# A change to a kernel

A Trainium2 kernel in raw Bass. Each change is traced through the code before it is run; then its result is given, and at the end why.

## The inputs

The reference program's inputs, by name, type and shape:

~~~text
x: float32 [8, 112, 256]
ctx_1024: float32 [8, 375, 256]
mask_BxS2_ff1: float32 [8, 375]
L0_xattn_Wq: float32 [256, 256]
L0_xattn_bq: float32 [256]
L0_xattn_Wk: float32 [256, 256]
L0_xattn_bk: float32 [256]
L0_xattn_Wv: float32 [256, 256]
L0_xattn_bv: float32 [256]
L0_xattn_Wo: float32 [256, 256]
L0_xattn_bo: float32 [256]
L0_ffn_Wg: float32 [256, 8]
L0_ffn_W1: float32 [8, 256, 1024]
L0_ffn_b1: float32 [8, 1024]
L0_ffn_W2: float32 [8, 1024, 256]
L0_ffn_b2: float32 [8, 256]
L1_xattn_Wq: float32 [256, 256]
L1_xattn_bq: float32 [256]
L1_xattn_Wk: float32 [256, 256]
L1_xattn_bk: float32 [256]
L1_xattn_Wv: float32 [256, 256]
L1_xattn_bv: float32 [256]
L1_ffn_W1: float32 [1024, 256]
L1_ffn_b1: float32 [1024]
L1_ffn_W2: float32 [256, 1024]
L1_ffn_b2: float32 [256]
L1_ffn_scale: float32 []
~~~

## The kernel

This version passes the check below. Parts that the changes do not touch are left out, as marked.

~~~python
from contextlib import ExitStack
import numpy as np
import concourse.bass as bass
from concourse import mybir
ALU = mybir.AluOpType
ACT = mybir.ActivationFunctionType
F32 = mybir.dt.float32
BF16 = mybir.dt.bfloat16
I32 = mybir.dt.int32
AX = mybir.AxisListType
P = 128
NB, S, D = 8, 112, 256
S2, KC = 375, 125
NKC = S2 // KC
DT = D // P
H, DK = 16, 16
E, F = 8, 1024
FT = F // P
CAP = NB * S // E
T = NB * S
EPS = 1e-5
PAIRS = 4
GROUPS = H // PAIRS
VW = DK + 1
RING = 4
SLOTS = 7
SCORE_STEPS = 3
SCORE_AT = {0: 0, 2: 1, 4: 2}
MAX_AT = {1: 0, 3: 1, 5: 2, 6: 3}
WEIGHTED_AT = {1: 0, 3: 1, 5: 2}
TILES = 8
PIPE = {
# ... lines 33 to 40 left out
FIRST_K = 1
QW, QCHUNKS, FIRST_Q = 2 * S, NB // 2, 1
Q_SLOTS = {2: "QX", 3: "QP"}
POOL_J = 1
GATHER_AHEAD = 3
AT_STEPS = NB + 5
FFN_AT = 9
NPAIR = NB // 2
def first_of(i):
    j = i - FFN_AT
    if j == 0:
        return 0
    return (j + 1) // 2 if j > 0 and j % 2 and (j + 1) // 2 < NPAIR else None
def second_of(i):
    return i - FFN_AT - 1 if 0 <= i - FFN_AT - 1 < NB else None
CTX_FILL = {"C2": 1, "C3": 1, "C4": 4, "C5": 1, "C6": 2}
CTX_BEFORE_EXPERTS = 10
def steps():
    for i in range(-1, NB + 2):
        for u in range(SLOTS):
            yield i, u
def blocks_of(step):
    return [divmod(2 * step + x, NKC) for x in range(2)]
def extras(i, u):
    for stage, behind in PIPE[u]:
        first = FIRST_K if stage[0] == "K" else 0
        if first <= i - behind < NB:
            yield stage, i - behind
    if u in Q_SLOTS and i >= 0 and i % 2 == 0 and i // 2 + 1 < QCHUNKS:
        yield Q_SLOTS[u], i // 2 + 1
def combined_in(i):
    return {0: (1, 2), 4: (6, 7)}.get(i, (i + 2,) if i < 4 else ())
def norm_orders():
    moments = [(n, b) for n in (1, 2) for b in range(NB)] + [(3, 0)]
    rows = [(n, b) for n in (1, 2) for b in range(NB)]
    for i in range(AT_STEPS):
        moments += [(3, b) for b in combined_in(i)]
        rows += [(4, i - 5)] * (i >= 5)
        rows += [(3, i)] * (i < NB)
        moments += [(4, i - 4)] * (0 <= i - 4 < NB)
    return ({k: n + 1 for n, k in enumerate(moments)}, {k: n + 1 for n, k in enumerate(rows)})
MOMENTS, ROWS_DONE = norm_orders()
def build(nc, A):
    out = A["out"]
    with ExitStack() as ctx:
        def sb(name, shape, dt=F32):
            return ctx.enter_context(nc.sbuf_tensor(name, shape, dt))
        def sem(name):
            return ctx.enter_context(nc.semaphore(name))
        xg_dram = nc.dram_tensor("expert_in_dram", (2 * T, D), F32).ap()
        even_dram = nc.dram_tensor("even_rows_dram", (NB, 4, D), F32).ap()
        u_dram = nc.dram_tensor("x_by_odd_rows_dram", (NPAIR, 4, 2 * S), F32).ap()
        eo_dram = nc.dram_tensor("expert_out_dram", (T, D), F32).ap()
        ctxT = sb("ctxT", [P, DT, NB * S2])
        xres = sb("xres", [S, NB, D])
        xn = sb("xn", [S, NB, D])
        xT = sb("xT", [P, DT, T])
# ... lines 98 to 112 left out
        heads = sb("heads", [P, 3 * DT * S2 + DT * 2 * T + 2 * PAIRS * 4 * S])
        at = [0]
        def cut(region, n):
            a = at[0]
            at[0] += n
            assert at[0] <= region.shape[1], (at[0], region.shape)
            return region[:, a:a + n]
# ... lines 120 to 122 left out
        at[0] = 0
        w_at1 = cut(heads, 2 * DT * D).rearrange("p (w k e) -> p w k e", w=2, k=DT)
        bq_wide = cut(heads, DT * S).rearrange("p (k s) -> p k s", k=DT)
        w1f = cut(heads, DT * F).rearrange("p (k f) -> p k f", k=DT)
        w2f = cut(heads, FT * D).rearrange("p (f o) -> p f o", f=FT)
        hid = [cut(heads, FT * S).rearrange("p (f s) -> p f s", f=FT) for _ in range(2)]
        w2b0 = cut(heads, FT * D).rearrange("p (f o) -> p f o", f=FT)
        wv_at1 = w_in[:, 0]
        vones = [sb(f"vones{n}", [P, NKC, H, VW]) for n in range(2)]
        ctxU = sb("ctxU", [P, 4 * S])
# ... lines 133 to 161 left out
        late = ring[:, :, :].rearrange("p a n -> p (a n)")
        at[0] = 0
# ... lines 164 to 172 left out
        pT1 = [cut(late, NKC * S).rearrange("p (c s) -> p c s", c=NKC) for _ in range(2)]
        sm1 = cut(late, 4 * NB).rearrange("p (b j) -> p b j", j=4)
        gT = [cut(late, FT * 2 * S).rearrange("p (f s) -> p f s", f=FT) for _ in range(2)]
        at_late = at[0]
        at[0] = 0
        ctx_flat = ctxT[:, :, :].rearrange("p k t -> p (k t)")
        w2b1 = cut(ctx_flat, FT * D).rearrange("p (f o) -> p f o", f=FT)
        at[0] = at_late
        def w2_part(w, m, j):
            return w.rearrange("p (r m) (j o) -> p m j r o", m=DT, j=4)[:, m, j]
        w2b = [w2b0, w2b1]
        uT = [cut(late, 2 * S) for _ in range(2)]
        ubc = [cut(late, 4 * 2 * S).rearrange("p (j s) -> p j s", j=4) for _ in range(2)]
        even2 = [cut(late, 4 * D).rearrange("p (j d) -> p j d", j=4) for _ in range(2)]
        odd = [cut(late, DT * 4).rearrange("p (k j) -> p k j", k=DT) for _ in range(2)]
        outs = [cut(late, D) for _ in range(2)]
        scale_t = sb("scale_t", [P, 1])
        ps = ctx.enter_context(nc.psum_tensor("ps", [P, 8, 512], F32))
        def bank(n):
            return ps[:, n, :]
        SPARE = (5, 6, 7)
        filled = [sem(f"bank{n}_filled") for n in range(8)] + [sem("tiles_filled")]
        drained = [sem(f"bank{n}_drained") for n in range(8)] + [sem("tiles_drained")]
        fills, drains = [0] * 9, [0] * 9
        place = {}
        def filled_at(key):
            n, c, _ = place[key]
            return filled[n], c
        def drained_at(key):
            n, _, c = place[key]
            return drained[n], c
        ld = {n: sem(f"loaded_{n}") for n in
              ("wq", "wk", "wv", "wo", "bias", "wg", "b1", "rows",
               "at1w", "at1rows", "ffnw", "mask", "ffnb1", "scale")}
# ... lines 207 to 215 left out
        xn_ready = sem("normalised_ready")
# ... lines 217 to 220 left out
        pv_units = sem("pv_units_done")
# ... lines 222 to 237 left out
        even_written = [sem(f"even_rows_written{n}") for n in range(2)]
        u_ready = sem("x_by_odd_rows_ready")
        u_written = [sem(f"x_by_odd_rows_written{n}") for n in range(2)]
        ld_u = [sem(f"x_by_odd_rows_loaded{n}") for n in range(2)]
        odd_ready = sem("odd_rows_ready")
        ld_even2 = [sem(f"even_rows_for_w2_loaded{n}") for n in range(2)]
        pre_ready = sem("first_layer_sums_ready")
        w2_ready = sem("w2_of_batch_ready")
        w2_pool_ready = sem("w2_of_batch_ready_by_gpsimd")
        gelu_ready = sem("gelu_ready")
        stored = [sem(f"out_stored{n}") for n in range(2)]
        dve = sem("dve_step")
# ... lines 250 to 253 left out
        def _(pe):
            def open_bank(key, n, fill=1):
                if drains[n]:
                    pe.wait_ge(drained[n], drains[n])
                fills[n] += fill
                drains[n] += 1
                place[key] = (n, fills[n], drains[n])
                return bank(n)
            def read(key):
                pe.wait_ge(*drained_at(key))
            ring_bank = [0]
            def next_bank(banks):
                ring_bank[0] += 1
                return banks[ring_bank[0] % len(banks)]
            def transpose_x(key, b, n):
                o = open_bank((key, b), n)[:, 0:DT * S].rearrange("p (k s) -> p k s", k=DT)
                for k in range(DT):
                    mm = pe.transpose(o[:, k, :], xn[:, b, k * P:(k + 1) * P], ident[0:S, 0:S])
                mm.then_inc(filled[n], 1)
            def project_k(b, ms):
                pe.wait_ge(ld_ctx[b], 16)
                for m in ms:
                    n = next_bank(SPARE)
                    o = open_bank(("K", b, m), n)
                    for k in range(DT):
                        mm = pe.matmul(o[:, 0:S2], w_in[:, 1, k, m * P:(m + 1) * P],
                                       ctxT[:, k, b * S2:(b + 1) * S2], start=k == 0, stop=k == DT - 1)
                    mm.then_inc(filled[n], 1)
            def turn_x(c):
                pe.wait_ge(xn_ready, 2 * (c + 1))
                for b in (2 * c, 2 * c + 1):
                    transpose_x("XT1", b, next_bank(SPARE))
            def project_q(c):
                for b in (2 * c, 2 * c + 1):
                    read(("XT1", b))
                for m in range(DT):
                    n = next_bank(SPARE)
                    o = open_bank(("Q", c, m), n)
                    for k in range(DT):
                        mm = pe.matmul(o[:, 0:QW], w_in[:, 0, k, m * P:(m + 1) * P],
                                       xT[:, k, c * QW:(c + 1) * QW], start=k == 0, stop=k == DT - 1)
                    mm.then_inc(filled[n], 1)
            def values(b, c):
                n = next_bank(SPARE)
                o = open_bank(("V", b, c), n)
                for k in range(DT):
                    mm = pe.matmul(o[0:KC, 0:D], ctxT[:, k, b * S2 + c * KC:b * S2 + (c + 1) * KC],
                                   w_in[:, 2, k, :], start=k == 0, stop=k == DT - 1)
                mm.then_inc(filled[n], 1)
            def open_tiles(key):
                if drains[TILES]:
                    pe.wait_ge(drained[TILES], drains[TILES])
                fills[TILES] += 1
                drains[TILES] += 1
                place[key] = (TILES, fills[TILES], drains[TILES])
# ... lines 309 to 316 left out
            def row_max(b, g):
                m, a = divmod(g, 2)
                read(("K", b, m))
                read(("Q", b // 2, m))
                open_tiles(("MX", b, g))
                for j in range(PAIRS):
                    rows = slice(32 * j, 32 * j + 32)
                    mm = pe.matmul(bank(j)[0:S, 0:S2], qz[rows, m, a, b * S:(b + 1) * S], kt[b % 3][rows, m, :],
                                   start=True, stop=True)
                mm.then_inc(filled[TILES], 1)
# ... lines 327 to 445 left out
            def expert_rows(e):
                n = 6 + e % 2
                pe.wait_ge(xe_loaded[e // 4], 16)
                transpose_x("XE", e, n)
# ... lines 450 to 461 left out
            def expert_down(e):
                n = 4 + e % 2
                read(("UP", e, 0))
                read(("UP", e, 1))
                o = open_bank(("DN", e), n)
                for ft in range(FT):
                    mm = pe.matmul(o[0:S, 0:D], hid[e % 2][:, ft, :], w2e[e % RING][:, ft, :],
                                   start=ft == 0, stop=ft == FT - 1)
                mm.then_inc(filled[n], 1)
# ... lines 471 to 499 left out
            def attend(stage, b):
                s = b % 2
                if stage == 0:
                    pe.wait_ge(xn_ready, ROWS_DONE[3, b])
                    transpose_x("XT3", b, 0)
                elif stage == 1:
                    if b == 0:
                        read("WQK")
                        read("WQKB")
                    read(("XT3", b))
                    o = open_bank(("QK", b), 1)
                    for m in range(DT):
                        for k in range(DT):
                            pe.matmul(o[:, m * S:(m + 1) * S], wqk[:, k, m * P:(m + 1) * P],
                                      xT[:, k, b * S:(b + 1) * S], start=k == 0, stop=k == DT - 1)
                    for k in range(DT):
                        mm = pe.matmul(o[0:S, 2 * S:2 * S + 1], xT[:, k, b * S:(b + 1) * S],
                                       qk_bias[:, DT + k:DT + k + 1], start=k == 0, stop=k == DT - 1)
                    mm.then_inc(filled[1], 1)
                elif stage == 2:
                    read(("QK", b))
                    o = open_bank(("S1", b), 2 + s)
                    for k in range(DT):
                        mm = pe.matmul(o[0:S, 0:S2], qkT[s][:, k, :], ctxT[:, k, b * S2:(b + 1) * S2],
                                       start=k == 0, stop=k == DT - 1)
                    mm.then_inc(filled[2 + s], 1)
                elif stage == 3:
                    pe.wait_ge(exp_ready, b + 1)
                    o = open_bank(("PT", b), 4)
                    for c in range(NKC):
                        mm = pe.transpose(o[0:KC, c * S:(c + 1) * S], pr[s][0:S, c * KC:(c + 1) * KC],
                                          ident[0:S, 0:S])
                    mm.then_inc(filled[4], 1)
                elif stage == 4:
                    read(("PT", b))
                    for c in range(NKC):
                        read(("CV", NKC * b + c))
                    o = open_bank(("O1", b), 6)
                    for c in range(NKC):
                        mm = pe.matmul(o[0:S, 0:D], pT1[s][0:KC, c, :], ctxV[0:KC, NKC * b + c, :],
                                       start=c == 0, stop=c == NKC - 1)
                    mm.then_inc(filled[6], 1)
                elif stage == 5:
                    pe.wait_ge(xn_ready, ROWS_DONE[4, b])
                    transpose_x("XT4", b, 7)
            def by_odd_rows(p):
                for b in (2 * p, 2 * p + 1):
                    read(("XT4", b))
                n = 5
                o = open_bank(("U", p), n)
                for x, b in enumerate((2 * p, 2 * p + 1)):
                    for k in range(DT):
                        mm = pe.matmul(o[0:4, x * S:(x + 1) * S], xT[:, k, b * S + 2:b * S + 10:2],
                                       xT[:, k, b * S:(b + 1) * S], start=k == 0, stop=k == DT - 1)
                mm.then_inc(filled[n], 1)
            def first_layer(p):
                if p == 0:
                    pe.wait_ge(ld["ffnw"], 32)
                for b in (2 * p, 2 * p + 1):
                    read(("XT4", b))
                for n in range(4):
                    o = open_bank(("F1", p, n), n)
                    for f in range(2):
                        ft = 2 * n + f
                        for k in range(DT):
                            mm = pe.matmul(o[:, f * 2 * S:(f + 1) * 2 * S], w1f[:, k, ft * P:(ft + 1) * P],
                                           xT[:, k, 2 * p * S:2 * (p + 1) * S], start=k == 0, stop=k == DT - 1)
                    mm.then_inc(filled[n], 1)
            def second_layer(b):
                p, x = divmod(b, 2)
                pe.wait_ge(gelu_ready, FT * (p + 1))
                pe.wait_ge(w2_ready, b + 1)
                pe.wait_ge(w2_pool_ready, b + 1)
                n = 4 + x
                o = open_bank(("F2", b), n)
                for ft in range(FT):
                    mm = pe.matmul(o[0:S, 0:D], gT[p % 2][:, ft, x * S:(x + 1) * S], w2b[x][:, ft, :],
                                   start=ft == 0, stop=ft == FT - 1)
                mm.then_inc(filled[n], 1)
            for i in range(FFN_AT + NB + 1):
                for stage in (4, 2, 3, 1, 0):
                    if 0 <= i - stage < NB:
                        attend(stage, i - stage)
                if first_of(i) is not None:
                    first_layer(first_of(i))
                if second_of(i) is not None:
                    second_layer(second_of(i))
                if 0 <= i - 5 < NB:
                    attend(5, i - 5)
                if 0 <= i - 7 < NB and i % 2:
                    by_odd_rows((i - 7) // 2)
        @block.scalar
        def _(act):
            n_act = [0]
            def step(ins):
                n_act[0] += 1
                ins.then_inc(acts, 1)
                act.wait_ge(acts, n_act[0])
            def full(key):
                n = place[key][0]
                act.wait_ge(*filled_at(key))
                return None if n == TILES else bank(n), drained[n]
            act.dma_start(w_in[:, 1, :, :], A["L0_xattn_Wk"].rearrange("(k p) n -> p k n", p=P)).then_inc(ld["wk"], 16)
# ... lines 603 to 606 left out
            act.dma_start(wg[:, :, :], A["L0_ffn_Wg"].rearrange("(k p) n -> p k n", p=P)).then_inc(ld["wg"], 16)
            act.dma_start(browL0[:, :], A["L0_xattn_bo"].partition_broadcast(S)).then_inc(ld["rows"], 16)
            act.dma_start(b1col[:, :, :], A["L0_ffn_b1"]).then_inc(ld["b1"], 16)
            act.dma_start(fb1col[:, :], A["L1_ffn_b1"]).then_inc(ld["ffnb1"], 16)
            def copy_xT(key, b):
                o, free = full((key, b))
                act.activation(xT[:, :, b * S:(b + 1) * S], o[:, 0:DT * S].rearrange("p (k s) -> p k s", k=DT),
                               ACT.Copy).then_inc(free, 1)
            def place_k(b, ms):
                if b >= 3:
                    act.wait_ge(*filled_at(("ST", b - 3, SCORE_STEPS - 1)))
                for m in ms:
                    o, free = full(("K", b, m))
                    act.activation(kt[b % 3][:, m, :], o[:, 0:S2], ACT.Identity, bias=bcol[:, 1, m:m + 1])\
                       .then_inc(free, 1)
            def place_q(c):
                for m in range(DT):
                    o, free = full(("Q", c, m))
                    for a in range(2):
                        ins = act.activation(qz[:, m, a, c * QW:(c + 1) * QW], o[:, 0:QW], ACT.Identity,
                                             bias=bq_par[:, m, a:a + 1], scale=parity[:, a:a + 1])
                    ins.then_inc(free, 1)
            def copy_chunk(c):
                for b in (2 * c, 2 * c + 1):
                    copy_xT("XT1", b)
            def copy_v(b, c):
                if c == 0 and b >= 2:
                    act.wait_ge(pv_units, SCORE_STEPS * (b - 1))
                o, free = full(("V", b, c))
                act.activation(vones[b % 2][0:KC, c, :, 0:DK],
                               o[0:KC, 0:D].rearrange("p (h w) -> p h w", h=H), ACT.Copy).then_inc(free, 1)
# ... lines 638 to 643 left out
            def exps(b, step):
                w = SCORE_STEPS * b + step
                o, free = full(("ST", b, step))
                if w >= 2:
                    act.wait_ge(pv_units, w - 1)
                act.activation(pT[w % 2][0:KC, :, :], ps[0:KC, 0:PAIRS, 0:2 * QW], ACT.Exp, scale=DK ** -0.5)\
                   .then_inc(free, 1)
# ... lines 651 to 683 left out
            def copy_context_values(n):
                for _ in range(n):
                    t = chunks_done[0]
                    chunks_done[0] += 1
                    o, free = full(("CV", t))
                    act.activation(ctxV[0:KC, t, :], o[0:KC, 0:D], ACT.Copy).then_inc(free, 1)
# ... lines 690 to 697 left out
            def hidden(e):
                if e >= 2:
                    act.wait_ge(*filled_at(("DN", e - 2)))
                o, free = full(("UP", e, 0))
                for f in range(4):
                    ins = act.activation(hid[e % 2][:, f, :], o[:, f * S:(f + 1) * S], ACT.Relu,
                                         bias=b1col[:, e, f:f + 1])
                ins.then_inc(free, 1)
# ... lines 706 to 713 left out
            def attend(stage, b):
                s = b % 2
                if stage == 0:
                    copy_xT("XT3", b)
                elif stage == 1:
                    if b == 0:
                        act.wait_ge(*drained_at("WQKB"))
                    if b >= 2:
                        act.wait_ge(*drained_at(("S1", b - 2)))
                    o, free = full(("QK", b))
                    act.activation(tq[s][0:S, :], o[0:S, 2 * S:2 * S + 1], ACT.Identity, bias=bqbk[0:S, :])
                    for m in range(DT):
                        ins = act.activation(qkT[s][:, m, :], o[:, m * S:(m + 1) * S], ACT.Identity,
                                             bias=qk_bias[:, m:m + 1])
                    ins.then_inc(free, 1)
                elif stage == 2:
                    act.wait_ge(at_ready, b + 1)
                    if b >= 2:
                        act.wait_ge(*filled_at(("PT", b - 2)))
                    act.activation(pr[s][0:S, :], sc[s][0:S, :], ACT.Exp, bias=sm1[0:S, b, 1:2],
                                   scale=DK ** -0.5, accum_out=sm1[0:S, b, 2:3]).then_inc(exp_ready, 1)
                elif stage == 3:
                    o, free = full(("PT", b))
                    if b >= 2:
                        act.wait_ge(*filled_at(("O1", b - 2)))
                    act.activation(pT1[s][0:KC, :, :], o[0:KC, 0:NKC * S].rearrange("p (c s) -> p c s", c=NKC),
                                   ACT.Copy).then_inc(free, 1)
                elif stage == 5:
                    copy_xT("XT4", b)
            def place_u(p):
                if p == 0:
                    act.wait_ge(ld["scale"], 16)
                if p >= 2:
                    act.wait_ge(u_written[p % 2], 16 * (p // 2))
                o, free = full(("U", p))
                act.activation(uT[p % 2][0:4, :], o[0:4, 0:2 * S], ACT.Copy, scale=scale_t[0:4, :]).then_inc(free, 1)
            def gelu(p):
                if p == 0:
                    act.wait_ge(ld["ffnb1"], 16)
                for ft in range(FT):
                    if ft % 2 == 0:
                        act.wait_ge(pre_ready, 4 * p + ft // 2 + 1)
                    act.activation(gT[p % 2][:, ft, :], gT[p % 2][:, ft, :], ACT.Gelu, bias=fb1col[:, ft:ft + 1])\
                       .then_inc(gelu_ready, 1)
            o, free = full("WQK")
            act.activation(wqk[:, :, :], o[:, 0:DT * D].rearrange("p (k e) -> p k e", k=DT), ACT.Copy)\
               .then_inc(free, 1)
            o, free = full("WQKB")
            act.activation(qk_bias[:, :], o[:, 0:2 * DT], ACT.Copy)
            act.activation(bqbk[0:S, :], o[0:S, 2 * DT:2 * DT + 1], ACT.Copy).then_inc(free, 1)
            copy_context_values(NB * NKC - chunks_done[0])
            for i in range(FFN_AT + NB + 1):
                for stage in (3, 1, 2, 0):
                    if 0 <= i - stage < NB:
                        attend(stage, i - stage)
                if 0 <= i - 5 < NB:
                    attend(5, i - 5)
                if 0 <= i - 7 < NB and i % 2:
                    place_u((i - 7) // 2)
                if first_of(i) is not None:
                    gelu(first_of(i))
        @block.vector
        def _(v):
            n_dve = [0]
            def step(ins):
                n_dve[0] += 1
                ins.then_inc(dve, 1)
                v.wait_ge(dve, n_dve[0])
            def full(key):
                n = place[key][0]
                v.wait_ge(*filled_at(key))
                return None if n == TILES else bank(n), drained[n]
            def drained_by_me(key):
                v.wait_ge(*drained_at(key))
            def moments(b):
                step(v.bn_stats(stats[:, b, :], xres[:, b, :]))
                step(v.bn_aggr(mv[:, b, :], stats[:, b, :]))
                v.tensor_scalar(veps[:, b:b + 1], mv[:, b, 1:2], EPS, None, ALU.add).then_inc(var_ready, 1)
            def normalise(norm, b):
                v.wait_ge(rstd_ready, MOMENTS[norm, b])
                v.tensor_scalar(xn[:, b, :], xres[:, b, :], mv[:, b, 0:1], rstd[:, b:b + 1],
                                ALU.subtract, ALU.mult).then_inc(xn_ready, 1)
# ... lines 796 to 817 left out
            def row_max(b, g):
                _, free = full(("MX", b, g))
                v.tensor_reduce(mneg[:, b % 2, PAIRS * g:PAIRS * (g + 1)], ps[0:S, 0:PAIRS, 0:S2], AX.X, ALU.max,
                                negate=True).then_inc(free, 1)
# ... lines 822 to 891 left out
            v.wait_ge(ld["b1"], 16)
            v.wait_ge(*filled_at(("ST", NB - 1, SCORE_STEPS - 1)))
            v.tensor_copy(bq_wide[:, :, :], bcol[:, 2, :].unsqueeze(2).broadcast_to([P, DT, S]))\
             .then_inc(bq_ready, 1)
            def finish(e):
                o, free = full(("DN", e))
                v.wait_ge(ld_b2[e % 2], 16 * (e // 2 + 1))
                if e >= 2:
                    v.wait_ge(eo_stored[e % 2], 16 * (e // 2))
                v.tensor_tensor(eo[e % 2][:, :], o[0:S, 0:D], b2row[e % 2][:, :], ALU.add).then_inc(free, 1)
            for e in range(E):
                if e >= 2:
                    v.wait_ge(*filled_at(("DN", e - 2)))
                o, free = full(("UP", e, 1))
                for f in range(4):
                    ins = v.tensor_scalar(hid[e % 2][:, 4 + f, :], o[:, f * S:(f + 1) * S],
                                          b1col[:, e, 4 + f:5 + f], 0.0, ALU.add, ALU.max)
                ins.then_inc(free, 1)
                if e:
                    finish(e - 1)
            finish(E - 1)
            def combine(b):
                v.wait_ge(got_rows[b], 16)
                step(v.scalar_tensor_tensor(xres[:, b, :], xn[:, b, :], gate[:, b:b + 1], xres[:, b, :],
                                            ALU.mult, ALU.add))
                moments(b)
            def attend(stage, b):
                s = b % 2
                if stage == 2:
                    o, free = full(("S1", b))
                    v.wait_ge(mask_ready, b + 1)
                    if b >= 2:
                        v.wait_ge(exp_ready, b - 1)
                    v.scalar_tensor_tensor(sc[s][0:S, :], o[0:S, 0:S2], tq[s][0:S, :], maskr[0:S, b, :],
                                           ALU.add, ALU.add).then_inc(free, 1)
                    drained_by_me(("S1", b))
                    step(v.tensor_reduce(sm1[0:S, b, 0:1], sc[s][0:S, :], AX.X, ALU.max, negate=True))
                    v.tensor_scalar(sm1[0:S, b, 1:2], sm1[0:S, b, 0:1], DK ** -0.5, None, ALU.mult)\
                     .then_inc(at_ready, 1)
                elif stage == 4:
                    v.wait_ge(exp_ready, b + 1)
                    step(v.reciprocal(sm1[0:S, b, 3:4], sm1[0:S, b, 2:3]))
                    o, free = full(("O1", b))
                    v.wait_ge(xbv_ready, b + 1)
                    v.scalar_tensor_tensor(xres[:, b, :], o[0:S, 0:D], sm1[0:S, b, 3:4], xres[:, b, :],
                                           ALU.mult, ALU.add).then_inc(free, 1)
                    drained_by_me(("O1", b))
                    moments(b)
            def add_rank_one_to_sums(p):
                s = p % 2
                if p >= 2:
                    v.wait_ge(*filled_at(("F2", 2 * p - 3)))
                v.wait_ge(ld_u[s], 16 * (p // 2 + 1))
                for n in range(4):
                    o, free = full(("F1", p, n))
                    for f in range(2):
                        for x in range(2):
                            even = (2 * p + x) * S + 1 + 2 * n
                            ins = v.scalar_tensor_tensor(gT[s][:, 2 * n + f, x * S:(x + 1) * S],
                                                         ubc[s][:, n, x * S:(x + 1) * S], xT[:, f, even:even + 1],
                                                         o[:, (2 * f + x) * S:(2 * f + x + 1) * S], ALU.mult, ALU.add)
                    ins.then_inc(free, 1)
                    drained_by_me(("F1", p, n))
                    v.sem_inc(pre_ready, 1)
            def second_weights(b):
                s = b % 2
                if b == 0:
                    v.wait_ge(ld["scale"], 16)
                    v.wait_ge(ld["ffnw"], 32)
                if b >= 2:
                    v.wait_ge(w2_pool_ready, b - 1)
                drained_by_me(("XT4", b))
                step(v.tensor_scalar(odd[s][:, :, :], xT[:, :, b * S + 10:b * S + 18:2], scale_t[:, :], None, ALU.mult))
                v.sem_inc(odd_ready, 1)
                if b >= 2:
                    v.wait_ge(*filled_at(("F2", b - 2)))
                v.wait_ge(ld_even2[s], 16 * (b // 2 + 1))
                for m in range(DT):
                    for j in range(4 - POOL_J):
                        ins = v.scalar_tensor_tensor(w2_part(w2b[s], m, j),
                                                     even2[s][:, j, :].rearrange("p (o r) -> p r o", r=4),
                                                     odd[s][:, m, j:j + 1], w2_part(w2f, m, j), ALU.mult, ALU.add)
                ins.then_inc(w2_ready, 1)
            def finish_ffn(b):
                o, free = full(("F2", b))
                v.wait_ge(xb2_ready, b + 1)
                if b >= 2:
                    v.wait_ge(stored[b % 2], 16 * (b // 2))
                v.tensor_tensor(outs[b % 2][0:S, :], o[0:S, 0:D], xres[:, b, :], ALU.add).then_inc(free, 1)
            combine(0)
            for i in range(FFN_AT + NB + 1):
                if 0 <= i - 5 < NB:
                    normalise(4, i - 5)
                if i < NB:
# ... lines 986 to 989 left out
                    if 0 <= i - stage < NB:
                        attend(stage, i - stage)
                if first_of(i) is not None:
                    add_rank_one_to_sums(first_of(i))
                if 0 <= i - FFN_AT < NB:
                    second_weights(i - FFN_AT)
                if second_of(i) is not None:
                    finish_ffn(second_of(i))
        @block.gpsimd
        def _(g):
            n_pool = [0]
            def step(ins):
                n_pool[0] += 1
                ins.then_inc(pools, 1)
                g.wait_ge(pools, n_pool[0])
            def root(norm, b):
                g.wait_ge(var_ready, MOMENTS[norm, b])
                g.tensor_tensor(rstd[:, b:b + 1], veps[:, b:b + 1], neghalf[:, b:b + 1], ALU.pow)\
                 .then_inc(rstd_ready, 1)
            def diagonal(ap, base, pattern, cm):
                step(g.affine_select(out=ap, in_=ap, compare_op=ALU.not_equal, fill=1.0, base=base,
                                     pattern=pattern, channel_multiplier=cm))
# ... lines 1012 to 1052 left out
            def plus(b, r, s):
                g.tensor_tensor(xres[:, b, :], xres[:, b, :], browL1[:, r, :], ALU.add).then_inc(s, 1)
            for i in range(NB + GATHER_AHEAD):
                if i < NB:
# ... lines 1057 to 1063 left out
                if GATHER_AHEAD + 2 <= i < GATHER_AHEAD + 7:
                    g.wait_ge(xn_ready, ROWS_DONE[3, i - GATHER_AHEAD - 2])
                    plus(i - GATHER_AHEAD - 2, 0, xbv_ready)
            def add_rank_one(b):
                s = b % 2
                g.wait_ge(odd_ready, b + 1)
                if b >= 2:
                    g.wait_ge(*filled_at(("F2", b - 2)))
                g.wait_ge(ld_even2[s], 16 * (b // 2 + 1))
                parts = [(m, j) for m in range(DT) for j in range(4 - POOL_J, 4)]
                for m, j in parts:
                    ins = g.tensor_scalar(w2_part(w2b[s], m, j), even2[s][:, j, :].rearrange("p (o r) -> p r o", r=4),
                                          odd[s][:, m, j:j + 1], None, ALU.mult)
                step(ins)
                for m, j in parts:
                    ins = g.tensor_tensor(w2_part(w2b[s], m, j), w2_part(w2b[s], m, j), w2_part(w2f, m, j), ALU.add)
                ins.then_inc(w2_pool_ready, 1)
            for i in range(FFN_AT + NB + 1):
                if 5 <= i < NB:
                    g.wait_ge(xn_ready, ROWS_DONE[3, i])
                    plus(i, 0, xbv_ready)
                if 0 <= i - 4 < NB:
                    root(4, i - 4)
                if 0 <= i - 5 < NB:
                    g.wait_ge(xn_ready, ROWS_DONE[4, i - 5])
                    plus(i - 5, 1, xb2_ready)
                if 0 <= i - FFN_AT < NB:
                    add_rank_one(i - FFN_AT)
        @block.sync
        def _(sp):
            def wait_filled(key):
                sp.wait_ge(*filled_at(key))
            def kp_of(name, **kw):
                return A[name].rearrange("(k p) n -> p k n", p=P)
            def load_ctx(b):
                sp.dma_start(ctxT[:, :, b * S2:(b + 1) * S2],
                             A["ctxT"].rearrange("(k p) t -> p k t", p=P)[:, :, b * S2:(b + 1) * S2])\
                  .then_inc(ld_ctx[b], 16)
            def load_expert(e, parts=(0, 1)):
                n = e % RING
                if 0 in parts:
                    sp.dma_start(w1e[n], A["L0_ffn_W1"][e].rearrange("(k p) f -> p k f", p=P))\
                      .then_inc(ld_ring[n], 16)
                if 1 in parts:
                    sp.dma_start(w2e[n], A["L0_ffn_W2"][e].rearrange("(f p) o -> p f o", p=P))\
                      .then_inc(ld_ring[n], 16)
            def load_b2(e):
                sp.dma_start(b2row[e % 2][:, :], A["L0_ffn_b2"][e].partition_broadcast(S)).then_inc(ld_b2[e % 2], 16)
# ... lines 1112 to 1134 left out
            for half in range(2):
                sp.dma_start(xn[:, 4 * half:4 * half + 4, :],
                             xg_dram[0:T].rearrange("(e c) d -> c e d", e=E)[:, 4 * half:4 * half + 4, :])\
                  .then_inc(xe_loaded[half], 16)
            sp.dma_start(w1f, A["L1_ffn_W1"].rearrange("(k p) f -> p k f", p=P)).then_inc(ld["ffnw"], 16)
            sp.dma_start(w2f, A["L1_ffn_W2"].rearrange("(f p) o -> p f o", p=P)).then_inc(ld["ffnw"], 16)
            for e in range(E):
                wait_filled(("DN", e))
                if e + RING < E:
                    load_expert(e + RING)
                if e == E - RING:
                    sp.dma_start(maskr[0:S, :, :].rearrange("p b k -> p (b k)"),
                                 A["mask"].partition_broadcast(S)).then_inc(ld["mask"], 16)
                sp.wait_ge(*drained_at(("DN", e)))
                if e + 2 < E:
                    load_b2(e + 2)
                sp.dma_start(eo_dram[e * CAP:(e + 1) * CAP, :], eo[e % 2][:, :]).then_inc(eo_stored[e % 2], 16)
            def spread_even_rows(b):
                s = b % 2
                sp.wait_ge(xn_ready, ROWS_DONE[4, b])
                sp.dma_start(even_dram[b], xn[9:17:2, b, :]).then_inc(even_written[s], 16)
                sp.wait_ge(even_written[s], 16 * (b // 2 + 1))
                if b >= 2:
                    sp.wait_ge(w2_ready, b - 1)
                    sp.wait_ge(w2_pool_ready, b - 1)
                sp.dma_start(even2[s].rearrange("p j d -> p (j d)"),
                             even_dram[b].rearrange("j d -> (j d)").partition_broadcast(P)).then_inc(ld_even2[s], 16)
            def spread_u(p):
                s = p % 2
                sp.wait_ge(*drained_at(("U", p)))
                sp.dma_start(u_dram[p], uT[s][0:4, :]).then_inc(u_written[s], 16)
                sp.wait_ge(u_written[s], 16 * (p // 2 + 1))
                if p >= 2:
                    sp.wait_ge(pre_ready, 4 * (p - 1))
                sp.dma_start(ubc[s].rearrange("p j s -> p (j s)"),
                             u_dram[p].rearrange("j s -> (j s)").partition_broadcast(P)).then_inc(ld_u[s], 16)
            def store(b):
                sp.wait_ge(*drained_at(("F2", b)))
                sp.dma_start(out[b], outs[b % 2][0:S, :]).then_inc(stored[b % 2], 16)
            spread_even_rows(0)
            spread_even_rows(1)
            spread_u(0)
            for b in range(NB + 1):
                if b % 2 == 0 and b // 2 + 1 < NPAIR:
                    spread_u(b // 2 + 1)
                if b + 2 < NB:
                    spread_even_rows(b + 2)
                if b >= 1:
                    store(b - 1)
            for n in range(2):
                sp.wait_ge(stored[n], 16 * NB // 2)
BIAS_COLUMNS = ("L0_xattn_bq", "L0_xattn_bk", "L1_xattn_bq", "L1_xattn_bk", "L0_xattn_bv")
BY_HEAD = ("L0_xattn_bq", "L0_xattn_bk")
HEAD_ROWS = np.arange(D).reshape(DT, 2, PAIRS, DK).transpose(0, 2, 1, 3).reshape(-1)
_INS = {
# ... lines 1190 to 1214 left out
def kernel(**inputs):
# ... lines 1216 to 1222 left out
    for name, lay in _INS.items():
        a = _np.ascontiguousarray(lay(given))
        arrays[f"in_{name}"] = a
        aps[name] = nc.dram_tensor(f"in_{name}", a.shape, _mybir.dt.from_np(a.dtype), kind="ExternalInput").ap()
    aps["out"] = nc.dram_tensor("out_dram", (NB, S, D), _mybir.dt.float32, kind="ExternalOutput").ap()
# ... lines 1228 to 1231 left out
~~~

## The check

Each version is built for the chip and then run in the instruction-level simulator with its race detector on. The run must end, and the outputs must be finite and agree with the reference within bounds. A version can fail by a data race, a semaphore race, a deadlock, NaN or inf, wrong values, a read of memory that it has not written, or a refusal by the build. The simulator fills memory that was never written with NaN and refuses most reads of bytes that still belong to an earlier tile.

## Change 1, to the kernel above

~~~diff
--- before.py
+++ after.py
@@ -41,18 +41,19 @@
 FIRST_K = 1
 QW, QCHUNKS, FIRST_Q = 2 * S, NB // 2, 1
 Q_SLOTS = {2: "QX", 3: "QP"}
-POOL_J = 1
 GATHER_AHEAD = 3
 AT_STEPS = NB + 5
 FFN_AT = 9
 NPAIR = NB // 2
+FFN_STEPS = FFN_AT + 8
+QS = 4
+OQ = D // QS
 def first_of(i):
     j = i - FFN_AT
-    if j == 0:
-        return 0
-    return (j + 1) // 2 if j > 0 and j % 2 and (j + 1) // 2 < NPAIR else None
+    return {0: 0, 1: 1, 3: 2, 5: 3}.get(j)
 def second_of(i):
-    return i - FFN_AT - 1 if 0 <= i - FFN_AT - 1 < NB else None
+    j = i - FFN_AT
+    return {2: 0, 4: 1, 6: 2, 7: 3}.get(j)
 CTX_FILL = {"C2": 1, "C3": 1, "C4": 4, "C5": 1, "C6": 2}
 CTX_BEFORE_EXPERTS = 10
 def steps():
@@ -126,7 +127,8 @@
         w1f = cut(heads, DT * F).rearrange("p (k f) -> p k f", k=DT)
         w2f = cut(heads, FT * D).rearrange("p (f o) -> p f o", f=FT)
         hid = [cut(heads, FT * S).rearrange("p (f s) -> p f s", f=FT) for _ in range(2)]
-        w2b0 = cut(heads, FT * D).rearrange("p (f o) -> p f o", f=FT)
+        evenq = cut(heads, NB * D).rearrange("p (b o) -> p b o", b=NB)
+        odd2 = cut(heads, 2 * DT * 32).rearrange("p (n k j) -> p n k j", n=2, k=DT)
         wv_at1 = w_in[:, 0]
         vones = [sb(f"vones{n}", [P, NKC, H, VW]) for n in range(2)]
         ctxU = sb("ctxU", [P, 4 * S])
@@ -173,18 +175,10 @@
         pT1 = [cut(late, NKC * S).rearrange("p (c s) -> p c s", c=NKC) for _ in range(2)]
         sm1 = cut(late, 4 * NB).rearrange("p (b j) -> p b j", j=4)
         gT = [cut(late, FT * 2 * S).rearrange("p (f s) -> p f s", f=FT) for _ in range(2)]
-        at_late = at[0]
-        at[0] = 0
-        ctx_flat = ctxT[:, :, :].rearrange("p k t -> p (k t)")
-        w2b1 = cut(ctx_flat, FT * D).rearrange("p (f o) -> p f o", f=FT)
-        at[0] = at_late
-        def w2_part(w, m, j):
-            return w.rearrange("p (r m) (j o) -> p m j r o", m=DT, j=4)[:, m, j]
-        w2b = [w2b0, w2b1]
+        vT = [cut(late, 2 * S) for _ in range(2)]
+        evp = [cut(late, D) for _ in range(2)]
         uT = [cut(late, 2 * S) for _ in range(2)]
         ubc = [cut(late, 4 * 2 * S).rearrange("p (j s) -> p j s", j=4) for _ in range(2)]
-        even2 = [cut(late, 4 * D).rearrange("p (j d) -> p j d", j=4) for _ in range(2)]
-        odd = [cut(late, DT * 4).rearrange("p (k j) -> p k j", k=DT) for _ in range(2)]
         outs = [cut(late, D) for _ in range(2)]
         scale_t = sb("scale_t", [P, 1])
         ps = ctx.enter_context(nc.psum_tensor("ps", [P, 8, 512], F32))
@@ -239,11 +233,11 @@
         u_ready = sem("x_by_odd_rows_ready")
         u_written = [sem(f"x_by_odd_rows_written{n}") for n in range(2)]
         ld_u = [sem(f"x_by_odd_rows_loaded{n}") for n in range(2)]
+        zeros_ready = sem("even_rows_zeroed")
+        evp_ready = sem("even_rows_permuted")
         odd_ready = sem("odd_rows_ready")
-        ld_even2 = [sem(f"even_rows_for_w2_loaded{n}") for n in range(2)]
+        ld_even = [sem(f"even_rows_loaded{b}") for b in range(NB)]
         pre_ready = sem("first_layer_sums_ready")
-        w2_ready = sem("w2_of_batch_ready")
-        w2_pool_ready = sem("w2_of_batch_ready_by_gpsimd")
         gelu_ready = sem("gelu_ready")
         stored = [sem(f"out_stored{n}") for n in range(2)]
         dve = sem("dve_step")
@@ -565,29 +559,54 @@
                             mm = pe.matmul(o[:, f * 2 * S:(f + 1) * 2 * S], w1f[:, k, ft * P:(ft + 1) * P],
                                            xT[:, k, 2 * p * S:2 * (p + 1) * S], start=k == 0, stop=k == DT - 1)
                     mm.then_inc(filled[n], 1)
+            def by_odd_of_hidden(p):
+                s = p % 2
+                pe.wait_ge(gelu_ready, FT * (p + 1))
+                pe.wait_ge(odd_ready, 2 * (p + 1))
+                n = 6
+                o = open_bank(("LV", p), n)
+                for k in range(DT):
+                    for q in range(QS):
+                        mm = pe.matmul(o[32 * q:32 * q + 32, 0:2 * S], odd2[:, s, k, :], gT[s][:, DT * q + k, :],
+                                       start=k == 0, stop=k == DT - 1, skip_group_check=True)
+                mm.then_inc(filled[n], 1)
             def second_layer(b):
                 p, x = divmod(b, 2)
-                pe.wait_ge(gelu_ready, FT * (p + 1))
-                pe.wait_ge(w2_ready, b + 1)
-                pe.wait_ge(w2_pool_ready, b + 1)
                 n = 4 + x
                 o = open_bank(("F2", b), n)
                 for ft in range(FT):
-                    mm = pe.matmul(o[0:S, 0:D], gT[p % 2][:, ft, x * S:(x + 1) * S], w2b[x][:, ft, :],
-                                   start=ft == 0, stop=ft == FT - 1)
-                mm.then_inc(filled[n], 1)
-            for i in range(FFN_AT + NB + 1):
+                    pe.matmul(o[0:S, 0:D], gT[p % 2][:, ft, x * S:(x + 1) * S], w2f[:, ft, :],
+                              start=ft == 0, stop=False)
+            def second_low_rank(b):
+                p, x = divmod(b, 2)
+                read(("LV", p))
+                pe.wait_ge(ld_even[b], 64)
+                n = place["F2", b][0]
+                pe.matmul(bank(n)[0:S, 0:D], vT[p % 2][:, x * S:(x + 1) * S], evenq[:, b, :],
+                          start=False, stop=True).then_inc(filled[n], 1)
+            for i in range(FFN_STEPS):
                 for stage in (4, 2, 3, 1, 0):
                     if 0 <= i - stage < NB:
                         attend(stage, i - stage)
+                if 0 <= i - 7 < NB and i % 2:
+                    by_odd_rows((i - 7) // 2)
                 if first_of(i) is not None:
                     first_layer(first_of(i))
                 if second_of(i) is not None:
-                    second_layer(second_of(i))
+                    p = second_of(i)
+                    by_odd_of_hidden(p)
+                    if p < NPAIR - 1:
+                        second_layer(2 * p)
+                        second_layer(2 * p + 1)
+                        second_low_rank(2 * p)
+                        second_low_rank(2 * p + 1)
+                    else:
+                        second_layer(2 * p)
+                        second_low_rank(2 * p)
+                        second_layer(2 * p + 1)
+                        second_low_rank(2 * p + 1)
                 if 0 <= i - 5 < NB:
                     attend(5, i - 5)
-                if 0 <= i - 7 < NB and i % 2:
-                    by_odd_rows((i - 7) // 2)
         @block.scalar
         def _(act):
             n_act = [0]
@@ -740,6 +759,11 @@
                                    ACT.Copy).then_inc(free, 1)
                 elif stage == 5:
                     copy_xT("XT4", b)
+                    act.wait_ge(xn_ready, ROWS_DONE[4, b])
+                    if b >= 2:
+                        act.wait_ge(even_written[s], 16 * (b // 2))
+                    act.activation(evp[s][0:32, :].rearrange("p (q i) -> p q i", q=QS),
+                                   xn[0:32, b, :].rearrange("p (i q) -> p q i", q=QS), ACT.Copy).then_inc(evp_ready, 1)
             def place_u(p):
                 if p == 0:
                     act.wait_ge(ld["scale"], 16)
@@ -755,6 +779,11 @@
                         act.wait_ge(pre_ready, 4 * p + ft // 2 + 1)
                     act.activation(gT[p % 2][:, ft, :], gT[p % 2][:, ft, :], ACT.Gelu, bias=fb1col[:, ft:ft + 1])\
                        .then_inc(gelu_ready, 1)
+            def place_v(p):
+                o, free = full(("LV", p))
+                if p >= 2:
+                    act.wait_ge(*filled_at(("F2", 2 * p - 3)))
+                act.activation(vT[p % 2][:, :], o[:, 0:2 * S], ACT.Copy).then_inc(free, 1)
             o, free = full("WQK")
             act.activation(wqk[:, :, :], o[:, 0:DT * D].rearrange("p (k e) -> p k e", k=DT), ACT.Copy)\
                .then_inc(free, 1)
@@ -762,16 +791,18 @@
             act.activation(qk_bias[:, :], o[:, 0:2 * DT], ACT.Copy)
             act.activation(bqbk[0:S, :], o[0:S, 2 * DT:2 * DT + 1], ACT.Copy).then_inc(free, 1)
             copy_context_values(NB * NKC - chunks_done[0])
-            for i in range(FFN_AT + NB + 1):
+            for i in range(FFN_STEPS):
                 for stage in (3, 1, 2, 0):
                     if 0 <= i - stage < NB:
                         attend(stage, i - stage)
-                if 0 <= i - 5 < NB:
-                    attend(5, i - 5)
                 if 0 <= i - 7 < NB and i % 2:
                     place_u((i - 7) // 2)
                 if first_of(i) is not None:
                     gelu(first_of(i))
+                if second_of(i) is not None:
+                    place_v(second_of(i))
+                if 0 <= i - 5 < NB:
+                    attend(5, i - 5)
         @block.vector
         def _(v):
             n_dve = [0]
@@ -893,6 +924,9 @@
             v.wait_ge(*filled_at(("ST", NB - 1, SCORE_STEPS - 1)))
             v.tensor_copy(bq_wide[:, :, :], bcol[:, 2, :].unsqueeze(2).broadcast_to([P, DT, S]))\
              .then_inc(bq_ready, 1)
+            v.wait_ge(pv_units, SCORE_STEPS * NB)
+            v.memset(evenq[:, :, :], 0.0).then_inc(zeros_ready, 1)
+            v.memset(odd2[:, :, :, :], 0.0).then_inc(zeros_ready, 1)
             def finish(e):
                 o, free = full(("DN", e))
                 v.wait_ge(ld_b2[e % 2], 16 * (e // 2 + 1))
@@ -953,25 +987,16 @@
                     ins.then_inc(free, 1)
                     drained_by_me(("F1", p, n))
                     v.sem_inc(pre_ready, 1)
-            def second_weights(b):
-                s = b % 2
+            def odd_rows(b):
+                p, x = divmod(b, 2)
                 if b == 0:
                     v.wait_ge(ld["scale"], 16)
-                    v.wait_ge(ld["ffnw"], 32)
-                if b >= 2:
-                    v.wait_ge(w2_pool_ready, b - 1)
+                    v.wait_ge(zeros_ready, 2)
+                if p >= 2:
+                    v.wait_ge(*filled_at(("LV", p - 2)))
                 drained_by_me(("XT4", b))
-                step(v.tensor_scalar(odd[s][:, :, :], xT[:, :, b * S + 10:b * S + 18:2], scale_t[:, :], None, ALU.mult))
-                v.sem_inc(odd_ready, 1)
-                if b >= 2:
-                    v.wait_ge(*filled_at(("F2", b - 2)))
-                v.wait_ge(ld_even2[s], 16 * (b // 2 + 1))
-                for m in range(DT):
-                    for j in range(4 - POOL_J):
-                        ins = v.scalar_tensor_tensor(w2_part(w2b[s], m, j),
-                                                     even2[s][:, j, :].rearrange("p (o r) -> p r o", r=4),
-                                                     odd[s][:, m, j:j + 1], w2_part(w2f, m, j), ALU.mult, ALU.add)
-                ins.then_inc(w2_ready, 1)
+                v.tensor_scalar(odd2[:, p % 2, :, 4 * x:4 * x + 4], xT[:, :, b * S + 10:b * S + 18:2], scale_t[:, :],
+                                None, ALU.mult).then_inc(odd_ready, 1)
             def finish_ffn(b):
                 o, free = full(("F2", b))
                 v.wait_ge(xb2_ready, b + 1)
@@ -979,7 +1004,7 @@
                     v.wait_ge(stored[b % 2], 16 * (b // 2))
                 v.tensor_tensor(outs[b % 2][0:S, :], o[0:S, 0:D], xres[:, b, :], ALU.add).then_inc(free, 1)
             combine(0)
-            for i in range(FFN_AT + NB + 1):
+            for i in range(FFN_STEPS):
                 if 0 <= i - 5 < NB:
                     normalise(4, i - 5)
                 if i < NB:
@@ -990,11 +1015,12 @@
                     if 0 <= i - stage < NB:
                         attend(stage, i - stage)
                 if first_of(i) is not None:
+                    for b in (2 * first_of(i), 2 * first_of(i) + 1):
+                        odd_rows(b)
                     add_rank_one_to_sums(first_of(i))
-                if 0 <= i - FFN_AT < NB:
-                    second_weights(i - FFN_AT)
                 if second_of(i) is not None:
-                    finish_ffn(second_of(i))
+                    for b in (2 * second_of(i), 2 * second_of(i) + 1):
+                        finish_ffn(b)
         @block.gpsimd
         def _(g):
             n_pool = [0]
@@ -1064,21 +1090,7 @@
                 if GATHER_AHEAD + 2 <= i < GATHER_AHEAD + 7:
                     g.wait_ge(xn_ready, ROWS_DONE[3, i - GATHER_AHEAD - 2])
                     plus(i - GATHER_AHEAD - 2, 0, xbv_ready)
-            def add_rank_one(b):
-                s = b % 2
-                g.wait_ge(odd_ready, b + 1)
-                if b >= 2:
-                    g.wait_ge(*filled_at(("F2", b - 2)))
-                g.wait_ge(ld_even2[s], 16 * (b // 2 + 1))
-                parts = [(m, j) for m in range(DT) for j in range(4 - POOL_J, 4)]
-                for m, j in parts:
-                    ins = g.tensor_scalar(w2_part(w2b[s], m, j), even2[s][:, j, :].rearrange("p (o r) -> p r o", r=4),
-                                          odd[s][:, m, j:j + 1], None, ALU.mult)
-                step(ins)
-                for m, j in parts:
-                    ins = g.tensor_tensor(w2_part(w2b[s], m, j), w2_part(w2b[s], m, j), w2_part(w2f, m, j), ALU.add)
-                ins.then_inc(w2_pool_ready, 1)
-            for i in range(FFN_AT + NB + 1):
+            for i in range(FFN_STEPS):
                 if 5 <= i < NB:
                     g.wait_ge(xn_ready, ROWS_DONE[3, i])
                     plus(i, 0, xbv_ready)
@@ -1087,8 +1099,6 @@
                 if 0 <= i - 5 < NB:
                     g.wait_ge(xn_ready, ROWS_DONE[4, i - 5])
                     plus(i - 5, 1, xb2_ready)
-                if 0 <= i - FFN_AT < NB:
-                    add_rank_one(i - FFN_AT)
         @block.sync
         def _(sp):
             def wait_filled(key):
@@ -1151,14 +1161,14 @@
                 sp.dma_start(eo_dram[e * CAP:(e + 1) * CAP, :], eo[e % 2][:, :]).then_inc(eo_stored[e % 2], 16)
             def spread_even_rows(b):
                 s = b % 2
-                sp.wait_ge(xn_ready, ROWS_DONE[4, b])
-                sp.dma_start(even_dram[b], xn[9:17:2, b, :]).then_inc(even_written[s], 16)
+                sp.wait_ge(evp_ready, b + 1)
+                sp.dma_start(even_dram[b], evp[s][9:17:2, :]).then_inc(even_written[s], 16)
+                if b == 0:
+                    sp.wait_ge(zeros_ready, 2)
                 sp.wait_ge(even_written[s], 16 * (b // 2 + 1))
-                if b >= 2:
-                    sp.wait_ge(w2_ready, b - 1)
-                    sp.wait_ge(w2_pool_ready, b - 1)
-                sp.dma_start(even2[s].rearrange("p j d -> p (j d)"),
-                             even_dram[b].rearrange("j d -> (j d)").partition_broadcast(P)).then_inc(ld_even2[s], 16)
+                for j in range(4):
+                    sp.dma_start(evenq[4 * s + j:P:32, b, j * OQ:(j + 1) * OQ],
+                                 even_dram[b, j].rearrange("(q i) -> q i", q=QS)).then_inc(ld_even[b], 16)
             def spread_u(p):
                 s = p % 2
                 sp.wait_ge(*drained_at(("U", p)))
@@ -1171,16 +1181,17 @@
             def store(b):
                 sp.wait_ge(*drained_at(("F2", b)))
                 sp.dma_start(out[b], outs[b % 2][0:S, :]).then_inc(stored[b % 2], 16)
-            spread_even_rows(0)
-            spread_even_rows(1)
-            spread_u(0)
-            for b in range(NB + 1):
-                if b % 2 == 0 and b // 2 + 1 < NPAIR:
-                    spread_u(b // 2 + 1)
-                if b + 2 < NB:
-                    spread_even_rows(b + 2)
-                if b >= 1:
-                    store(b - 1)
+            for p in range(NPAIR - 1):
+                spread_even_rows(2 * p)
+                spread_even_rows(2 * p + 1)
+                spread_u(p)
+            spread_even_rows(NB - 2)
+            store(0)
+            store(1)
+            spread_even_rows(NB - 1)
+            spread_u(NPAIR - 1)
+            for b in range(2, NB):
+                store(b)
             for n in range(2):
                 sp.wait_ge(stored[n], 16 * NB // 2)
 BIAS_COLUMNS = ("L0_xattn_bq", "L0_xattn_bk", "L1_xattn_bq", "L1_xattn_bk", "L0_xattn_bv")
~~~

### Trace

1. Hunks in order.
- Constants and schedule: `POOL_J` goes; `FFN_STEPS` = 17, `QS` = 4, `OQ` = 64; `first_of` and `second_of` become tables.
- `heads`: `w2b0` becomes `evenq` [P,8,256] and `odd2` [P,2,2,32].
- `late`: `w2b1` (in ctxT), `even2`, `odd` go; `vT`, `evp` come, and `uT`, `ubc`, `outs` move.
- Semaphores: `zeros_ready`, `evp_ready`, `ld_even[8]` added; `ld_even2`, `w2_ready`, `w2_pool_ready` dropped.
- PE: `by_odd_of_hidden` (bank 6), split `second_layer` / `second_low_rank` (banks 4, 5), `by_odd_rows` earlier.
- ACT: `evp` copies, `place_v`, `attend(5)` last.
- DVE: two memsets, `odd_rows` for `second_weights`, paired `finish_ffn`.
- GpSimd: `add_rank_one` removed.
- SP: permuted even rows scattered by four DMAs, new order of spreads and stores.

2. Does `heads` hold the cuts? Width is 2250 + 3584 + 3584 = 9418. The cuts are 1024 + 224 + 2048 + 2048 + 1792 = 7136, `evenq` to 9184, `odd2` to 9312. It fits. In `late`, 448 + 512 replaces 2048 + 16, so it shrinks.

3. Whose bytes do the memsets hit? Columns 7136 to 9312 belong to the first attention's operands, by size its last `pT` buffers. `exps` guards buffer w with `act.wait_ge(pv_units, w - 1)`, so `pv_units` counts consumed units, 24 in all. DVE waits for the last ST fill and for `v.wait_ge(pv_units, SCORE_STEPS * NB)`. No reader remains, and `hid` ends at 7136. The weighted code and the DVE step loop are left out, so whether a DVE drain needed for unit 24 lies later cannot be read directly. The printed code after this point contains only experts and later work, which leaves the drains before it.

4. Is the algebra unchanged? The old weight was w2f[f=2r+m, column j*64+o] + even_j[4o+r]*odd_j[m,p]. LV puts at partition 32q+jj the sum over k and p of `odd2[:, s, k, jj]` times `gT[s][:, 2q+k]`, so q is r. Batch x uses jj = 4x+j.
`evp` holds xn[4i+q] at q*64+i. `evenq[4 * s + j:P:32, b, j * OQ:(j + 1) * OQ]` receives row q at partition 32q+4x+j with x = b%2. For b=3, j=2 that is partitions 6, 38, 70, 102, columns 128 to 191. The other batch's jj rows of `vT` are nonzero, but meet zeros in `evenq`. The products agree.

5. Are all 128 rows of `vT` written? Four quadrants of 32 outputs fill them, since `odd2` is 32 wide and zeroed; `place_v` copies `o[:, 0:2 * S]`. Starts of 0, 32, 64, 96 are column tiles the Trainium skill's TensorE page names.
Do the interleaved groups clear one another? `start=k == 0` for quadrant q clears only that bank × quadrant, as the PSUM page states. The four partial sums survive.

6. Does the F2 group survive its split? `second_layer(0)` opens bank 4, `second_layer(1)` bank 5, then each low-rank matmul adds with `start=False`. No start hits bank 4 between; LV is bank 6. The fill increment rides on the last matmul and `drains` counts once per F2 key. DVE cannot read before the sum is whole.

7. Who orders the first reads? w2f: PE waits `ld["ffnw"], 32` in `first_layer(0)`, covering both DMAs. gT: `gelu_ready`, 8(p+1), in `by_odd_of_hidden`. odd2: `odd_ready`, 2(p+1), with `zeros_ready` 2 before the first write. evenq: `ld_even[b], 64` equals four DMAs of 16, a full count with no partial threshold, and SP waits `zeros_ready` before the first scatter.

8. Overwrites. `odd2[p%2]` at p=2 waits LV(0) filled. `vT` at p=2 waits F2(1), the last low-rank of p=0; PE completes matmuls in order. `gT` at p=2 also waits F2(1). `evp[s]` at b=2 waits `even_written[0]` ≥ 16, the write from b=0; at b=7, 48 on lane 1, the write of b=5. `evenq` has a distinct b slice. Moved `late` bytes held expert weights; the first new writer, `evp(0)`, follows XT4 filled, which PE issues after all experts. No overwrite is left loose.

9. Trips: first layers at i = 9, 10, 12, 14; second at 11, 13, 15, 16; U at 7, 9, 11, 13; XT4 at 5 to 12.
Does moving `by_odd_rows` ahead of XT4 starve it? U(0) at i=7 reads b=0,1 from i=5,6; U(3) at 13 reads b=6,7 from 11,12. `first_layer(3)` at 14 is later still. Every source is earlier on PE.

10. Can PE and ACT lock at i=11? PE: O1(7), U(2), LV(0), F2(0), F2(1), low rank. LV waits bank 6 drained by DVE's O1(7), which precedes `finish_ffn` there. F2(1) waits bank 5 drained by `place_u(2)`, which ACT does before `place_v(0)`. Low rank waits `place_v(0)`, which waits only LV filled. ACT's XT4 copy of b=6 comes after, as does PE's transpose. The circle is open.

11. Can SP lock? even 0,1 need `evp` at i=5,6; u(0) needs ACT i=7. `evp(2)`, at the end of i=7, needs only even(0). even 2,3, then u(1) needs ACT i=9. gelu(1) at i=10 needs DVE, which needs `ld_u[1]` from u(1), preceded by `evp(3)` from i=8. even 4,5 need ACT i=9,10; u(2) needs `place_u(2)` and `pre_ready` 4.
`evp(6)` at i=11 needs even(4) written, which SP reaches after u(1). store 0,1 need F2 drained at DVE i=11, low-rank inputs being loaded long before. even(7) needs ACT i=12 after gelu(2), whose `ld_u[0]` 32 comes from u(2), already issued. u(3) needs `place_u(3)` at i=13 and `pre_ready` 8. `finish_ffn(2)` needs `stored[0]` 16, issued before; `finish_ffn(4)` at 15 needs store(2), behind u(3), met by then. At i=16 F2(6) waits `finish_ffn(4)`. Progress throughout.

12. Waits removed with the deleted blocks: DVE's XT4 wait moves to `odd_rows`, now before `add_rank_one_to_sums` reads xT. DVE's scale wait stays at b=0. GpSimd keeps root and plus, covering b=7 by i=12. `skip_group_check` only concerns the bookkeeping of the interleaved groups; its acceptance is not shown.

13. Operands: the ACT copy reads xn partitions 0 to 31 and writes 0 to 31, all written rows; SBUF to SBUF with three dims. The scatter steps 32 partitions in dim 0 only, as the DMA page demands. DVE writes 4-byte data.

14. No fault is met on the printed lines. The riskiest access is the early memset over the first attention's bytes, closed by `v.wait_ge(pv_units, SCORE_STEPS * NB)`. Residual doubt lies in left-out lines and the builder's view of four column tiles. The forecast is a pass.

Verdict before the run: it passes the check (chance of passing: 83 in 100).

### Result

The version passed the check. It also gave the right result on a Trainium2 chip.

## Why change 1 passed

A near version failed with a semaphore race:

~~~text
SemaphoreRace: PE (I-2366) waits for semaphore $194 even_rows_loaded >= 64, which can be met by SP (I-4638) (incremented it to 16), SP (I-4639) (incremented it to 32), SP (I-4640) (incremented it to 48), SP (I-4641) (incremented it to 64) and also by SP (I-4681) (incremented it to 336), SP (I-4682) (incremented it to 352), SP (I-4683) (incremented it to 368), SP (I-4684) (incremented it to 384): on hardware the wait may pass after either.
~~~

From that version to this one:

~~~diff
--- before.py
+++ after.py
@@ -237,5 +237,5 @@
         evp_ready = sem("even_rows_permuted")
         odd_ready = sem("odd_rows_ready")
-        ld_even = sem("even_rows_loaded")
+        ld_even = [sem(f"even_rows_loaded{b}") for b in range(NB)]
         pre_ready = sem("first_layer_sums_ready")
         gelu_ready = sem("gelu_ready")
@@ -581,5 +581,5 @@
                 p, x = divmod(b, 2)
                 read(("LV", p))
-                pe.wait_ge(ld_even, 64 * (b + 1))
+                pe.wait_ge(ld_even[b], 64)
                 n = place["F2", b][0]
                 pe.matmul(bank(n)[0:S, 0:D], vT[p % 2][:, x * S:(x + 1) * S], evenq[:, b, :],
@@ -1169,5 +1169,5 @@
                 for j in range(4):
                     sp.dma_start(evenq[4 * s + j:P:32, b, j * OQ:(j + 1) * OQ],
-                                 even_dram[b, j].rearrange("(q i) -> q i", q=QS)).then_inc(ld_even, 16)
+                                 even_dram[b, j].rearrange("(q i) -> q i", q=QS)).then_inc(ld_even[b], 16)
             def spread_u(p):
                 s = p % 2
~~~

The place most easily broken is the wait for the scattered even rows. Each batch's rows reach `evenq` by four DMAs on the sync queue, each adding 16, and PE reads `evenq[:, b, :]` after `pe.wait_ge(ld_even[b], 64)`. With one semaphore per batch, only those four DMAs can make 64, so the wait means all four have landed.

The near version had one `ld_even` for all batches and waited for `64 * (b + 1)`. The message shows the wait for 64, which is batch 0's, being reachable by I-4638 to I-4641 (16 to 64) and also by I-4681 to I-4684 (336 to 384), which by count are the sixth batch's four. SP issues later batches' scatters without waiting for earlier ones to land, so increments from a later batch can fill the count while one of batch 0's DMAs is still in flight.

The deciding rule is in the message and on the Trainium skill's DMA page: two DMAs in flight on one semaphore let a threshold that counts only one of them pass early; the page's cure is one semaphore per in-flight slot. Here a slot is a batch, and `[sem(f"even_rows_loaded{b}") for b in range(NB)]` gives it one.

The trace in hindsight. Step 7 decided it: it counts four DMAs of 16 against 64 on `ld_even[b]`, with no partial threshold. It did not name the shared-semaphore risk outright. Step 14 picked the memset as riskiest. Steps 3 and 8 lean on left-out lines for who held the reused bytes; the pass settles that for the simulator, and the correct chip result agrees. The pass also settles step 12's doubt whether `skip_group_check` is accepted.

To carry over. When several DMAs that may be in flight together feed one reader per batch, check that each increment a batch's wait does not count is ordered after that wait or after the increments it counts, and that the wait is for the full total of the counted ones.
